# Final attention layer: row sums of the last weight tile moved from GpSimd to TensorE, with extra clock-keeping matmuls

A Trainium2 kernel in raw Bass, reviewed for correctness before it was run.

## The reference

~~~python
import numpy as np
import jax
import jax.numpy as jnp
def _softmax(x, axis=-1):
    return jax.nn.softmax(x, axis=axis)
def _gelu(x):
    return jax.nn.gelu(x, approximate=True)
def _silu(x):
    return jax.nn.silu(x)
def _sigmoid(x):
    return jax.nn.sigmoid(x)
def _layernorm(x, axis=-1, eps=1e-05):
    m = jnp.mean(x, axis=axis, keepdims=True)
    v = jnp.var(x, axis=axis, keepdims=True)
    return (x - m) / jnp.sqrt(v + eps)
def _scatter_add(tgt, idx, src, axis=0):
    return tgt.at[idx].add(src)
def _segment_sum(src, seg, n):
    return jax.ops.segment_sum(src, seg, n)
kernel_name = 'mk_adj_preln_d4_adj_r2_a3d23a'
def setup_inputs(seed: int=0):
    np.random.seed(seed)
    _w = jnp.asarray
    def _rec_inputs():
        import jax
        import jax.numpy as jnp
        _gk = jax.random.key(seed)
        x = -0.0005963 + 1.001 * jax.random.normal(jax.random.fold_in(_gk, 1), (1354, 256), jnp.float32)
        _w = (1.0 + jnp.arange(1354, dtype=jnp.float32)) ** (-0.5)
        _w = _w / _w.mean()
        _pij = jnp.clip(0.0014771 * _w[:, None] * _w[None, :], 0.0, 1.0)
        _a = jax.random.uniform(jax.random.fold_in(_gk, 2), (1354, 1354)) < _pij
        _af = _a.astype(jnp.float32)
        adj = _af
        return (x, adj)
    x, adj = _rec_inputs()
    def _L0_gnn_setup():
        import jax, jax.numpy as jnp
        import numpy as np
        N = 3072
        D_IN = 256
        D_OUT = 256
        DENSITY = 0.005
        key = jax.random.key(seed)
        ks = jax.random.split(key, 12)
        x = jax.random.normal(ks[0], (N, D_IN), dtype=jnp.float32)
        adj_a = (jax.random.uniform(ks[1], (N, N)) < DENSITY).astype(jnp.float32)
        adj_b = (jax.random.uniform(ks[2], (N, N)) < DENSITY).astype(jnp.float32)
        W_sa = jax.random.normal(ks[3], (D_IN, D_OUT), dtype=jnp.float32) * (1.414 / np.sqrt(D_IN + D_OUT))
        a_sa = jax.random.normal(ks[4], (1, 2 * D_OUT), dtype=jnp.float32) * (1.414 / np.sqrt(1 + 2 * D_OUT))
        stdv = 1.0 / np.sqrt(D_OUT)
        W_gcnb = jax.random.uniform(ks[5], (D_IN, D_OUT), minval=-stdv, maxval=stdv, dtype=jnp.float32)
        b_gcnb = jax.random.uniform(ks[6], (D_OUT,), minval=-stdv, maxval=stdv, dtype=jnp.float32)
        s = 1.0 / np.sqrt(2 * D_IN)
        Wa = jax.random.uniform(ks[7], (1, 2 * D_IN), minval=-s, maxval=s, dtype=jnp.float32)
        ba = jax.random.uniform(ks[8], (1,), minval=-s, maxval=s, dtype=jnp.float32)
        Wb = jax.random.uniform(ks[9], (1, 2 * D_IN), minval=-s, maxval=s, dtype=jnp.float32)
        bb = jax.random.uniform(ks[10], (1,), minval=-s, maxval=s, dtype=jnp.float32)
        return {'x': x, 'adj_a': adj_a, 'adj_b': adj_b, 'W_sa': W_sa, 'a_sa': a_sa, 'W_gcnb': W_gcnb, 'b_gcnb': b_gcnb, 'Wa': Wa, 'ba': ba, 'Wb': Wb, 'bb': bb}
    _L0_gnn_all = _L0_gnn_setup()
    _L0_gnn_in = {k: v for k, v in _L0_gnn_all.items() if k in ('W_sa', 'a_sa', 'W_gcnb', 'b_gcnb', 'Wa', 'ba', 'Wb', 'bb')}
    del _L0_gnn_all
    def _L1_gnn_setup():
        import jax, jax.numpy as jnp
        import numpy as np
        N, F, H = (1536, 256, 4)
        D = F // H
        ALPHA = 0.5
        EPS = 1e-06
        def _batchnorm(x, gamma, beta):
            m = jnp.mean(x, axis=0)
            v = jnp.var(x, axis=0)
            return (x - m) * jax.lax.rsqrt(v + EPS) * gamma + beta
        def _masked_softmax(scores, mask):
            s = jnp.where(mask, scores, -jnp.inf)
            att = jax.nn.softmax(s, axis=-1)
            return jnp.where(mask, att, 0.0)
        def _mlp_block(x, Wm, bm, g, b):
            h = jax.nn.elu(x @ Wm.T + bm) + x
            return _batchnorm(h, g, b)
        key = jax.random.key(seed)
        ks = jax.random.split(key, 12)
        X = jax.random.normal(ks[0], (N, F), dtype=jnp.float32)
        eye = jnp.eye(N, dtype=jnp.float32)
        local = (jax.random.uniform(ks[1], (N, N)) < 32.0 / N).astype(jnp.float32)
        local = jnp.clip(local + eye, 0.0, 1.0)
        longr = (jax.random.uniform(ks[2], (N, N)) < 16.0 / N).astype(jnp.float32)
        longr = jnp.clip(longr + eye, 0.0, 1.0)
        W = jax.random.normal(ks[3], (H, D, D), dtype=jnp.float32) * 0.1
        V = jax.random.normal(ks[4], (H, 2, D, 1), dtype=jnp.float32) * 0.1
        return {'X': X, 'local_pattern': local, 'long_range_pattern': longr, 'W': W, 'V': V, 'enc_bn_gamma': jnp.ones((F,), jnp.float32), 'enc_bn_beta': jnp.zeros((F,), jnp.float32), 'enc_mlp_W': jax.random.normal(ks[5], (F, F), dtype=jnp.float32) * 0.02, 'enc_mlp_b': jnp.zeros((F,), jnp.float32), 'enc_mlp_bn_gamma': jnp.ones((F,), jnp.float32), 'enc_mlp_bn_beta': jnp.zeros((F,), jnp.float32), 'dec_mlp_W': jax.random.normal(ks[6], (F, F), dtype=jnp.float32) * 0.02, 'dec_mlp_b': jnp.zeros((F,), jnp.float32), 'dec_mlp_bn_gamma': jnp.ones((F,), jnp.float32), 'dec_mlp_bn_beta': jnp.zeros((F,), jnp.float32)}
    _L1_gnn_all = _L1_gnn_setup()
    _L1_gnn_in = {k: v for k, v in _L1_gnn_all.items() if k in ('W', 'V', 'enc_bn_gamma', 'enc_bn_beta', 'enc_mlp_W', 'enc_mlp_b', 'enc_mlp_bn_gamma', 'enc_mlp_bn_beta', 'dec_mlp_W', 'dec_mlp_b', 'dec_mlp_bn_gamma', 'dec_mlp_bn_beta')}
    del _L1_gnn_all
    def _L2_gnn_setup():
        import jax, jax.numpy as jnp
        import numpy as np
        N = 8192
        D_IN = 256
        D_OUT = 256
        AVG_DEG = 32.0
        key = jax.random.key(seed)
        k1, k2, k3, k4 = jax.random.split(key, 4)
        p = AVG_DEG / N
        adjacency = (jax.random.uniform(k1, (N, N)) < p).astype(jnp.float32)
        adjacency = jnp.maximum(adjacency, adjacency.T)
        node_degree = jnp.sum(adjacency, axis=1, keepdims=True) + 1.0
        x = jax.random.normal(k2, (N, D_IN), dtype=jnp.float32)
        W = jax.random.normal(k3, (D_IN, D_OUT), dtype=jnp.float32) * (1.0 / np.sqrt(D_IN))
        b = jax.random.normal(k4, (D_OUT,), dtype=jnp.float32) * 0.01
        return {'x': x, 'adjacency': adjacency, 'node_degree': node_degree, 'W': W, 'b': b}
    _L2_gnn_all = _L2_gnn_setup()
    _L2_gnn_in = {k: v for k, v in _L2_gnn_all.items() if k in ('W', 'b')}
    del _L2_gnn_all
    def _L3_gnn_setup():
        import jax, jax.numpy as jnp
        import numpy as np
        N = 4096
        DIN = 256
        DOUT = 256
        TAU = 1.0
        EPS = 1e-08
        NORM_EPS = 1e-08
        key = jax.random.key(seed)
        k1, k2, k3 = jax.random.split(key, 3)
        x = jax.random.normal(k1, (N, DIN), dtype=jnp.float32)
        adj = jax.random.uniform(k2, (N, N), dtype=jnp.float32)
        limit = float(np.sqrt(6.0 / (DIN + DOUT)))
        weight = jax.random.uniform(k3, (DIN, DOUT), dtype=jnp.float32, minval=-limit, maxval=limit)
        bias = jnp.zeros((DOUT,), dtype=jnp.float32)
        return {'x': x, 'adj': adj, 'weight': weight, 'bias': bias}
    _L3_gnn_all = _L3_gnn_setup()
    _L3_gnn_in = {k: v for k, v in _L3_gnn_all.items() if k in ('weight', 'bias')}
    del _L3_gnn_all
    return {'x': x, 'adj': adj, 'L0_gnn_W_sa': _L0_gnn_in['W_sa'], 'L0_gnn_a_sa': _L0_gnn_in['a_sa'], 'L0_gnn_W_gcnb': _L0_gnn_in['W_gcnb'], 'L0_gnn_b_gcnb': _L0_gnn_in['b_gcnb'], 'L0_gnn_Wa': _L0_gnn_in['Wa'], 'L0_gnn_ba': _L0_gnn_in['ba'], 'L0_gnn_Wb': _L0_gnn_in['Wb'], 'L0_gnn_bb': _L0_gnn_in['bb'], 'L1_gnn_W': _L1_gnn_in['W'], 'L1_gnn_V': _L1_gnn_in['V'], 'L1_gnn_enc_bn_gamma': _L1_gnn_in['enc_bn_gamma'], 'L1_gnn_enc_bn_beta': _L1_gnn_in['enc_bn_beta'], 'L1_gnn_enc_mlp_W': _L1_gnn_in['enc_mlp_W'], 'L1_gnn_enc_mlp_b': _L1_gnn_in['enc_mlp_b'], 'L1_gnn_enc_mlp_bn_gamma': _L1_gnn_in['enc_mlp_bn_gamma'], 'L1_gnn_enc_mlp_bn_beta': _L1_gnn_in['enc_mlp_bn_beta'], 'L1_gnn_dec_mlp_W': _L1_gnn_in['dec_mlp_W'], 'L1_gnn_dec_mlp_b': _L1_gnn_in['dec_mlp_b'], 'L1_gnn_dec_mlp_bn_gamma': _L1_gnn_in['dec_mlp_bn_gamma'], 'L1_gnn_dec_mlp_bn_beta': _L1_gnn_in['dec_mlp_bn_beta'], 'L2_gnn_W': _L2_gnn_in['W'], 'L2_gnn_b': _L2_gnn_in['b'], 'L3_gnn_weight': _L3_gnn_in['weight'], 'L3_gnn_bias': _L3_gnn_in['bias']}
def reference(x, adj, L0_gnn_W_sa, L0_gnn_a_sa, L0_gnn_W_gcnb, L0_gnn_b_gcnb, L0_gnn_Wa, L0_gnn_ba, L0_gnn_Wb, L0_gnn_bb, L1_gnn_W, L1_gnn_V, L1_gnn_enc_bn_gamma, L1_gnn_enc_bn_beta, L1_gnn_enc_mlp_W, L1_gnn_enc_mlp_b, L1_gnn_enc_mlp_bn_gamma, L1_gnn_enc_mlp_bn_beta, L1_gnn_dec_mlp_W, L1_gnn_dec_mlp_b, L1_gnn_dec_mlp_bn_gamma, L1_gnn_dec_mlp_bn_beta, L2_gnn_W, L2_gnn_b, L3_gnn_weight, L3_gnn_bias):
    import jax
    import jax.numpy as jnp
    def _L0_gnn_ref(x, adj_a, adj_b, W_sa, a_sa, W_gcnb, b_gcnb, Wa, ba, Wb, bb):
        import jax, jax.numpy as jnp
        import numpy as np
        N = 3072
        D_IN = 256
        D_OUT = 256
        DENSITY = 0.005
        type_sum_a = adj_a @ x
        type_sum_b = adj_b @ x
        attn_a = jax.nn.sigmoid(jnp.concatenate([type_sum_a, x], axis=1) @ Wa.T + ba)
        attn_b = jax.nn.sigmoid(jnp.concatenate([type_sum_b, x], axis=1) @ Wb.T + bb)
        h = x @ W_sa
        Hd = h.shape[1]
        s_left = h @ a_sa[0, :Hd]
        s_right = h @ a_sa[0, Hd:]
        scores = s_left[:, None] + s_right[None, :]
        e = jnp.where(adj_a != 0, jnp.exp(-jax.nn.leaky_relu(scores, 0.01)), 0.0)
        attn = e / (jnp.sum(e, axis=1, keepdims=True) + 1e-05)
        x_a = attn @ h
        x_b = adj_b @ (x @ W_gcnb) + b_gcnb
        return jax.nn.sigmoid(attn_a * x_a + attn_b * x_b)
    def _L1_gnn_ref(X, local_pattern, long_range_pattern, W, V, enc_bn_gamma, enc_bn_beta, enc_mlp_W, enc_mlp_b, enc_mlp_bn_gamma, enc_mlp_bn_beta, dec_mlp_W, dec_mlp_b, dec_mlp_bn_gamma, dec_mlp_bn_beta):
        import jax, jax.numpy as jnp
        import numpy as np
        N, F, H = (1536, 256, 4)
        D = F // H
        ALPHA = 0.5
        EPS = 1e-06
        def _batchnorm(x, gamma, beta):
            m = jnp.mean(x, axis=0)
            v = jnp.var(x, axis=0)
            return (x - m) * jax.lax.rsqrt(v + EPS) * gamma + beta
        def _masked_softmax(scores, mask):
            s = jnp.where(mask, scores, -jnp.inf)
            att = jax.nn.softmax(s, axis=-1)
            return jnp.where(mask, att, 0.0)
        def _mlp_block(x, Wm, bm, g, b):
            h = jax.nn.elu(x @ Wm.T + bm) + x
            return _batchnorm(h, g, b)
        n = X.shape[0]
        Xh = X.reshape(n, H, D).transpose(1, 0, 2)
        Xw = jnp.einsum('hnd,hde->hne', Xh, W)
        f1 = jnp.einsum('hnd,hd->hn', Xw, V[:, 0, :, 0])
        f2 = jnp.einsum('hnd,hd->hn', Xw, V[:, 1, :, 0])
        sig = jax.nn.sigmoid(f1[:, :, None] + f2[:, None, :])
        lmask = (local_pattern != 0)[None]
        gmask = (long_range_pattern != 0)[None]
        local_att = _masked_softmax(local_pattern[None] * sig, lmask)
        long_att = _masked_softmax(long_range_pattern[None] * sig, gmask)
        att = ALPHA * long_att + (1.0 - ALPHA) * local_att
        Xa = jnp.einsum('hij,hjd->hid', att, Xw)
        Xc = Xa.transpose(1, 0, 2).reshape(n, F)
        Xn = _batchnorm(Xc, enc_bn_gamma, enc_bn_beta)
        emb = _mlp_block(Xn, enc_mlp_W, enc_mlp_b, enc_mlp_bn_gamma, enc_mlp_bn_beta)
        Yh = emb.reshape(n, H, D).transpose(1, 0, 2)
        Y = jnp.einsum('hij,hjd->hid', att, Yh)
        Y = jnp.einsum('hnd,hed->hne', Y, W)
        Yc = Y.transpose(1, 0, 2).reshape(n, F)
        Yc = jax.nn.elu(Yc)
        out = _mlp_block(Yc, dec_mlp_W, dec_mlp_b, dec_mlp_bn_gamma, dec_mlp_bn_beta)
        return out
    def _L2_gnn_ref(x, adjacency, node_degree, W, b):
        import jax, jax.numpy as jnp
        import numpy as np
        N = 8192
        D_IN = 256
        D_OUT = 256
        AVG_DEG = 32.0
        n = adjacency.shape[0]
        a_hat = adjacency + jnp.eye(n, dtype=adjacency.dtype)
        dinv = jax.lax.rsqrt(node_degree)
        a_norm = dinv * a_hat * dinv
        pooled = a_norm @ x + x
        return jax.nn.relu(pooled @ W + b)
    def _L3_gnn_ref(x, adj, weight, bias):
        import jax, jax.numpy as jnp
        import numpy as np
        N = 4096
        DIN = 256
        DOUT = 256
        TAU = 1.0
        EPS = 1e-08
        NORM_EPS = 1e-08
        h = x @ weight
        norm = jnp.linalg.norm(h, axis=1, keepdims=True)
        h_norm = h / jnp.maximum(norm, NORM_EPS)
        sim = h_norm @ h_norm.T
        attn_logits = sim / TAU + jnp.log(adj + EPS)
        attn = jax.nn.softmax(attn_logits, axis=1)
        out = attn @ h + bias
        return out
    deg = jnp.maximum((adj != 0).astype(jnp.float32).sum(-1), 1.0)
    h = jnp.maximum(_layernorm(x, axis=-1), 0.0)
    x = x + _L0_gnn_ref(h, adj, adj, L0_gnn_W_sa, L0_gnn_a_sa, L0_gnn_W_gcnb, L0_gnn_b_gcnb, L0_gnn_Wa, L0_gnn_ba, L0_gnn_Wb, L0_gnn_bb)
    h = jnp.maximum(_layernorm(x, axis=-1), 0.0)
    x = x + _L1_gnn_ref(h, adj, adj, L1_gnn_W, L1_gnn_V, L1_gnn_enc_bn_gamma, L1_gnn_enc_bn_beta, L1_gnn_enc_mlp_W, L1_gnn_enc_mlp_b, L1_gnn_enc_mlp_bn_gamma, L1_gnn_enc_mlp_bn_beta, L1_gnn_dec_mlp_W, L1_gnn_dec_mlp_b, L1_gnn_dec_mlp_bn_gamma, L1_gnn_dec_mlp_bn_beta)
    h = jnp.maximum(_layernorm(x, axis=-1), 0.0)
    x = x + _L2_gnn_ref(h, adj, deg[..., None], L2_gnn_W, L2_gnn_b)
    h = jnp.maximum(_layernorm(x, axis=-1), 0.0)
    x = x + _L3_gnn_ref(h, adj, L3_gnn_weight, L3_gnn_bias)
    return x
_drawn_inputs = setup_inputs
def setup_inputs(seed=0):
    import zlib
    import numpy as np
    out = dict(_drawn_inputs(seed))
    spreads = {'L1_gnn_enc_bn_gamma': (1.0, 0.2),
     'L1_gnn_enc_bn_beta': (0.0, 2.0),
     'L1_gnn_enc_mlp_b': (0.0, 0.8),
     'L1_gnn_enc_mlp_bn_gamma': (1.0, 0.2),
     'L1_gnn_enc_mlp_bn_beta': (0.0, 0.1),
     'L1_gnn_dec_mlp_b': (0.0, 0.8),
     'L1_gnn_dec_mlp_bn_gamma': (1.0, 0.2),
     'L1_gnn_dec_mlp_bn_beta': (0.0, 0.1),
     'L3_gnn_bias': (0.0, 0.1)}
    factors = {'L0_gnn_a_sa': 32.68, 'L0_gnn_b_gcnb': 8.0, 'L0_gnn_Wa': 4.963, 'L2_gnn_b': 8.0}
    for name, (base, spread) in spreads.items():
        noise = np.random.default_rng([zlib.crc32(name.encode()), seed]).standard_normal(out[name].shape)
        drawn = base * np.exp(spread * noise) if base else spread * noise
        out[name] = jnp.asarray(drawn.astype(out[name].dtype))
    for name, factor in factors.items():
        out[name] = (out[name] * factor).astype(out[name].dtype)
    return out
~~~

## The kernel before

This version passed the check below.

Parts that the change does not touch are left out, as marked.

~~~python
from contextlib import ExitStack
import concourse.bass as bass
from concourse import mybir
F32 = mybir.dt.float32
F16 = mybir.dt.float16
ALU = mybir.AluOpType
ACT = mybir.ActivationFunctionType
AX_X = mybir.AxisListType.X
ds = bass.ds
P = 128
LN_EPS = 1e-5
BN_EPS = 1e-6
L0_EPS = 1e-5
ADJ_EPS = 1e-8
NORM_EPS = 1e-8
def gnn_stack(nc, x_in, adj_t, weights, blocks, cols, rows, out):
    N = out.shape[0]
    D = out.shape[1]
    T = -(-N // P)
    NP = T * P
    W = adj_t.shape[1]
    NC = 3
    C = W // NC
    LAST = N - (T - 1) * P
    F = D // P
    H = 4
    DH = D // H
    RING = 4
# ... lines 29 to 33 left out
    NR = 3 * D + 2
    with ExitStack() as ctx:
        def sb(name, width, dt=F32):
            return ctx.enter_context(nc.sbuf_tensor("sb_" + name, [P, width], dt))
        def sem(name):
            return ctx.enter_context(nc.semaphore(name))
# ... lines 40 to 58 left out
        DG = D + 2
# ... lines 60 to 90 left out
        ps = ctx.enter_context(nc.psum_tensor("ps", [P, 8, 512], F32))
# ... lines 92 to 97 left out
        TR = -(-T // 2)
        NCONST = 11
        spill = nc.dram_tensor("spill", [2 * T * P, W], F32, kind="Internal").ap()
        def fm(a, width=NP):
            return a[:, :].rearrange("p (f n) -> p f n", f=F)
        def chunks(a, f=0, width=NP):
            return a[:, f * width:f * width + W].rearrange("p (c n) -> p c n", c=NC)
        adj_ld = [sem(f"adj_loaded{j}") for j in range(T)]
# ... lines 106 to 148 left out
        X_CUTS = (0, 4, 8, T)
        CD = 4
# ... lines 151 to 153 left out
        HALVES = ((0, CD), (CD, T))
# ... lines 155 to 161 left out
        MISC = ([("frow", hd, c) for hd in range(H) for c in range(NC)]
                + [(k, pr, c) for pr in range(2) for k, n in (("sums", 2), ("spread", NC)) for c in range(n)])
        ER = -(-T // 4)
        SR = DH + 1
        ST = 512 // SR
        N0, NE, ND, N3 = T, H * T, 2 * T, T
        B0, BE, BD, B3 = 0, N0, N0 + NE, N0 + NE + ND
        def node_block(a, f, q):
            return a[:, :].rearrange("p (t d) -> p t d", d=D)[:, 4 * q:min(4 * q + 4, T), f * P:(f + 1) * P]
        def bank_block(bank, q):
            k = min(4, T - 4 * q)
            return ps[:, bank, 0:k * P].rearrange("p (t d) -> p t d", d=P)
        def by_node(dst, bank, k):
            for c0, c1_, nu in ((0, ER - 1, 4), (ER - 1, ER, T - 4 * (ER - 1))):
                yield (dst[:, 4 * c0:4 * (c1_ - 1) + nu].rearrange("p (c u) -> p c u", u=nu),
# ... lines 177 to 179 left out
        def _(sp):
            for k in range(3):
                a, b = X_CUTS[k], X_CUTS[k + 1]
                sp.dma_start(x[:, a * D:b * D].rearrange("p (t d) -> p t d", d=D),
                             x_in[a * P:b * P, :].rearrange("(t p) d -> p t d", p=P)).then_inc(x_ld[k], 16)
            def load_w(dst, src, s):
                sp.dma_start(dst.rearrange("p (f n) -> p f n", f=F),
                             src.rearrange("(f p) n -> p f n", p=P)).then_inc(s, 16)
            load_w(a2, cols["a2"], w0_loaded)
            load_w(wt[:, W_SA_T * F * D:(W_SA_T + 1) * F * D], weights[W_SA_T], w0_loaded)
# ... lines 190 to 205 left out
            for hd in range(H):
                if hd % 2:
                    with sp.Fori(0, T) as j:
                        sp.wait_ge(tile_masked, BE + hd * T + j + 1)
                        sp.sem_inc(ring_saved, 1)
                    continue
                for j in range(T):
                    slot = (BE + hd * T + j) % RING
                    sp.wait_ge(tile_masked, BE + hd * T + j + 1)
                    sp.dma_start(spill[k * P:(k + 1) * P, :], ring[:, slot * W:(slot + 1) * W])\
                      .then_inc(saved[k % 2], 16)
# ... lines 217 to 238 left out
        def _(pool):
# ... lines 240 to 248 left out
            pool.affine_select(out=epsv[:, T - 1:T], in_=epsv[:, T - 1:T], compare_op=ALU.is_ge, fill=0.0,
                               base=LAST - 1, pattern=[[0, 1]], channel_multiplier=-1).then_inc(consts, 1)
            pool.memset(ones[:, :], 1.0).then_inc(consts, 1)
            pool.memset(ones16[:, :], 1.0).then_inc(consts, 1)
            pool.memset(mhalf[:, :], -0.5).then_inc(consts, 1)
# ... lines 254 to 265 left out
            def batch_power(k, blocks_=range(F)):
                for f in blocks_:
                    pool.wait_ge(bn_var, F * k + f + 1)
                    pool.tensor_tensor(bnv[:, f:f + 1], bnv[:, f:f + 1], mhalf[:, 0:1], ALU.pow).then_inc(bn_pow, 1)
            def node_values(j, base):
                pool.wait_ge(tile_used, base + j - 1)
                pool.tensor_copy(vs[:, ds((j % 2) * D, D)], h[:, ds(j * D, D)]).then_inc(vs_ready, 1)
            def sum_weights(j, base, before):
                pool.wait_ge(tile_masked, base + j + 1)
                pool.wait_ge(tile_summed, before + j)
                pool.tensor_tensor(s_acc[:, 0:W], s_acc[:, 0:W], ring[:, ds(((base + j) % RING) * W, W)],
                                   ALU.add).then_inc(tile_summed, 1)
            norm_power(0)
            pool.memset(s_acc[:, :], 0.0).then_inc(accs_zero, 1)
            pool.memset(d_acc[:, :], 0.0).then_inc(accs_zero, 1)
            pool.wait_ge(accs_zero, 2)
            def sum_adjacency(j):
                pool.tensor_tensor(d_acc[:, 0:W], d_acc[:, 0:W], at[:, ds(j * W, W)],
                                   ALU.add).then_inc(tile_summed, 1)
                pool.wait_ge(tile_summed, j + 1)
            with pool.Fori(0, CD) as j:
                pool.wait_ge(cast_dve, j + 1)
                sum_adjacency(j)
            with pool.Fori(CD, T) as j:
                pool.wait_ge(cast_act, j - CD + 1)
                sum_adjacency(j)
            pool.wait_ge(h_done, T)
            for j in range(2):
                pool.tensor_copy(vs[:, j * D:(j + 1) * D], h[:, j * D:(j + 1) * D]).then_inc(vs_ready, 1)
                sum_weights(j, B0, T)
            with pool.Fori(2, T) as j:
                node_values(j, B0)
                sum_weights(j, B0, T)
            norm_power(1)
            pool.wait_ge(tile_used, B0 + N0)
            link(pool.memset(vs[:, :], 1.0))
            pool.wait_ge(h_done, 2 * T)
            for hd in range(H):
                with pool.Fori(0, T) as j:
                    pool.wait_ge(tile_used, BE + hd * T + j - 1)
                    pool.tensor_copy(vs[:, ds(((hd * T + j) % 2) * P + (hd % 2) * (2 * P + DH), DH)],
                                     h[:, ds(j * D + hd * DH, DH)]).then_inc(vs_ready, 1)
            batch_power(0)
            def pair_values(pr, j):
                pool.tensor_copy(vs[:, ds(((pr * T + j) % 2) * P, P)],
                                 h[:, ds(j * D + pr * P, P)]).then_inc(vs_ready, 1)
            batch_power(1, (0,))
            pool.wait_ge(emb_act, ER)
            pool.wait_ge(tile_used, BE + NE)
            for j in range(2):
                pair_values(0, j)
            batch_power(1, (1,))
            for pr in range(2):
                if pr == 1:
                    pool.wait_ge(emb_dve, ER)
                with pool.Fori(2 * (1 - pr), T) as j:
                    pool.wait_ge(tile_used, BD + pr * T + j - 1)
                    pair_values(pr, j)
            batch_power(2)
            norm_power(2)
            pool.wait_ge(tile_used, BD + ND)
            pool.memset(s_acc[:, :], 0.0).then_inc(tile_summed, 1)
            norm_power(3)
            for k, (a, b) in enumerate(HALVES):
                pool.wait_ge(nrm_done, k + 1)
                pool.tensor_tensor(nsum[:, a:b], n2[:, a:b], mhalf[:, a:b], ALU.pow).then_inc(nrm_pow, 1)
            pool.wait_ge(hn_copied, T)
            pool.wait_ge(tile_used, B3)
            with pool.Fori(0, T) as j:
                node_values(j, B3)
                sum_weights(j, B3, 2 * T + 1)
        @block.scalar
        def _(act):
            act.preload_act_table(ACT.Exp)
            act.wait_ge(consts, NCONST)
            def norm_apply(layer, halves=(0, 1), split=False):
                for k in halves:
                    a, b = HALVES[k]
                    act.wait_ge(lnpow, 2 * layer + k + 1)
                    for t in range(a, b):
                        act.activation(h[:, t * D:(t + 1) * D], x[:, t * D:(t + 1) * D], ACT.Relu,
                                       bias=nmr[:, t:t + 1], scale=rstd[:, t:t + 1]).then_inc(h_done, 1)
                    if split:
                        act.wait_ge(h_done, T * layer + b)
                        act.activation(h_hi[:, a * D:b * D], h[:, a * D:b * D], ACT.Copy).then_inc(h16_hi, 1)
            def copy_aggregate(done, count, dst):
                act.wait_ge(done, count)
                act.activation(chunks(dst), ps[:, 0:NC, 0:C], ACT.Copy).then_inc(agg_copied, 1)
            norm_apply(0, split=True)
            for j in range(CD, T):
                if j == CD + 3:
                    act.wait_ge(srow_mm, 1)
                    act.activation(chunks(frow, 0, W), ps[:, 2:2 + NC, 0:C], ACT.Copy).then_inc(srow_copied, 1)
                act.wait_ge(adj_ld[j], 16)
                act.activation(at[:, j * W:(j + 1) * W], landing[j], ACT.Copy).then_inc(cast_act, 1)
            act.wait_ge(r3_copied, 8)
            def score_exp(j):
                act.wait_ge(tile_arg, j + 1)
                act.wait_ge(r3_copied, 8)
                act.activation(ring[:, ds((j % RING) * W, W)], tt[:, ds((j % 2) * W, W)], ACT.Exp,
                               bias=srt[:, ds(j, 1)], scale=-1.0).then_inc(tile_exp, 1)
            act.wait_ge(cast_dve, CD)
            with act.Fori(0, RING) as j:
                score_exp(j)
            copy_aggregate(agg_done, 1, ga)
            act.wait_ge(xb_added, 2 * T)
            act.activation(gates, gates, ACT.Tanh, scale=0.5).then_inc(gate_tanh, 1)
            with act.Fori(0, T) as t:
                act.wait_ge(gate_attn, 1)
                act.activation(xb[:, ds(t * D, D)], xb[:, ds(t * D, D)], ACT.Copy,
                               scale=attn[:, ds(t + T, 1)]).then_inc(xb_scaled, 1)
            with act.Fori(RING, T) as j:
                act.wait_ge(tile_used, j - RING + 1)
                act.wait_ge(tile_summed, T + j - RING + 1)
                score_exp(j)
            copy_aggregate(tile_used, B0 + T, gb)
            for r in range(TR):
                act.wait_ge(np_mixed, min(2 * r + 2, T))
                e = e_pair[r % 2][:, 0:min(2, T - 2 * r) * D]
                act.activation(e, e, ACT.Tanh, scale=0.5).then_inc(np_act, 1)
            norm_apply(1)
# ... lines 387 to 389 left out
            def exp(base, m):
                act.wait_ge(tile_tanh, base - BE + m + 1)
                act.wait_ge(tile_used, base + m - RING + 1)
                act.wait_ge(ring_saved, BE + NE if base == BD else base + m - RING + 1)
                act.wait_ge(f2_copied, 2 * H)
                act.activation(ring[:, ds(((base + m) % RING) * W, W)], tt[:, ds((m % 3) * W, W)], ACT.Exp,
                               scale=0.5).then_inc(tile_exp, 1)
            def tiles(base, a, b, head_of, node_of):
                with act.Fori(a, b) as m:
                    act.wait_ge(tile_exp, base + m - 1)
                    if base == BE:
# ... lines 401 to 403 left out
                    exp(base, m)
            def batch_affine(k, dst, src):
                act.wait_ge(bn_cols, F * k + 1)
                act.activation(chunks(dst), src, ACT.Identity, bias=bnv[:, 2 * F:2 * F + 1],
                               scale=bnv[:, F:F + 1]).then_inc(aff_act, 1)
            def elu_exp_part(n, f, nbias, ready, count):
# ... lines 410 to 440 left out
            SPLIT = T + 6
# ... lines 442 to 462 left out
            with act.Fori(0, T) as j:
                act.wait_ge(tile_used, B3 + j - RING + 1)
                act.wait_ge(tile_summed, 2 * T + 1 + j - RING + 1)
                for c in range(NC):
                    act.wait_ge(sim_mm, NC * j + c + 1)
# ... lines 468 to 472 left out
        def _(dve):
# ... lines 474 to 508 left out
            def copy_aggregate(done, count, dst):
                dve.wait_ge(done, count)
                dve.tensor_copy(chunks(dst, 1), ps[:, NC:2 * NC, 0:C]).then_inc(agg_copied, 1)
            def copy_rows(n, bank):
                dve.wait_ge(rows_mm, n)
                for a, b, w in ((0, 32 * (ER - 1), 512), (32 * (ER - 1), 96, NP - 512 * (ER - 1))):
                    dve.tensor_copy(row_buf[a:b, 0:w], ps[a:b, bank, 0:w]).then_inc(rows_copied, 1)
            def on_diagonal(values, done):
                for j in range(T):
                    d = at[:, j * W + j * P:j * W + min((j + 1) * P, W)]
# ... lines 519 to 567 left out
            def mask(n, j):
                dve.wait_ge(tile_exp, n + 1)
                w = ring[:, ds((n % RING) * W, W)]
                dve.tensor_tensor(w, w, at[:, ds(j * W, W)], ALU.mult).then_inc(tile_masked, 1)
            dve.wait_ge(cast_act, min(3, T - CD))
            score_arg(0)
            with dve.Fori(1, RING + 1) as j:
# ... lines 575 to 656 left out
            for hd in range(H):
                for d, v in by_node(f2[:, hd * T:(hd + 1) * T], 2, 2 * hd + 1):
                    dve.tensor_scalar(d, v, 0.5, None, ALU.mult).then_inc(f2_copied, 1)
            def masks(first, j0, j1):
                with dve.Fori(j0, j1) as j:
                    mask(first + j, j)
# ... lines 663 to 691 left out
            for hd in range(H):
# ... lines 693 to 708 left out
                else:
                    masks(first, 3, T)
            def batch_stats(k, f, src, gamma, beta):
                for c in range(NC):
                    last = dve.bn_stats(bnst[:, (f * NC + c) * 6:(f * NC + c + 1) * 6], src(c, min(C, N - c * C)))
# ... lines 714 to 721 left out
                dve.tensor_tensor(b, col(beta, f), b, ALU.subtract).then_inc(bn_cols, 1)
            def batch_affine(k, dst, src):
                dve.wait_ge(bn_cols, F * k + 2)
                dve.tensor_scalar(chunks(dst, 1), src, bnv[:, F + 1:F + 2], bnv[:, 2 * F + 1:2 * F + 2],
# ... lines 726 to 772 left out
            masks(BD + T, 7, T)
            dve.wait_ge(tile_masked, BD + ND)
            on_diagonal(deg1, diag_added)
            average(1)
# ... lines 777 to 783 left out
            for r in range(TR):
                dve.wait_ge(tr_done, 2 * TR + r + 1)
                a, b = 2 * r * D, min(2 * r + 2, T) * D
                dve.tensor_tensor(x[:, a:b], x[:, a:b], ps[:, 6 + r % 2, 0:b - a], ALU.add).then_inc(tr_copied, 1)
                if r:
# ... lines 789 to 794 left out
            def l2_scale(r):
                dve.wait_ge(np_mm, TR + r + 1)
                for u in range(min(2, T - 2 * r)):
                    dve.scalar_tensor_tensor(e_pair[r % 2][:, u * D:(u + 1) * D], ps[:, r % 4, u * D:(u + 1) * D],
                                             dinv[:, 2 * r + u:2 * r + u + 1], rowv[:, R_L2B:R_L2B + D], ALU.mult,
                                             ALU.add).then_inc(np_mixed, 1)
            l2_scale(0)
            for r in range(TR):
# ... lines 803 to 806 left out
                if r:
                    round_stats(3, r - 1)
                a, k = 2 * r * D, min(2, T - 2 * r) * D
                dve.wait_ge(np_mixed, T + min(2 * r + 2, T))
                dve.scalar_tensor_tensor(x[:, a:a + k], e_pair[r % 2][:, 0:k], 0.0, x[:, a:a + k], ALU.max,
                                         ALU.add).then_inc(np_done, 1)
# ... lines 813 to 836 left out
            for r in range(TR):
                if r == 2:
                    unit_rows(1)
                dve.wait_ge(hi_done, r + 1)
                k = min(2, T - 2 * r)
                hi = fm(h_hi)[:, :, 2 * r * P:(2 * r + k) * P]
                dve.tensor_tensor(fm(h_lo)[:, :, 2 * r * P:(2 * r + k) * P],
                                  ps[:, 6 + r % 2, 0:F * 2 * P].rearrange("p (f n) -> p f n", f=F)[:, :, 0:k * P],
                                  hi, ALU.subtract).then_inc(tr_copied, 1)
            dve.wait_ge(agg_done, 2)
            dve.wait_ge(diag_added, T)
            on_diagonal(ndeg1, diag_removed)
            dve.wait_ge(diag_removed, T)
            with dve.Fori(0, T) as j:
                dve.wait_ge(sim_exp, NC * j + NC)
                w = ring[:, ds(((B3 + j) % RING) * W, W)]
                dve.scalar_tensor_tensor(w, at[:, ds(j * W, W)], epsv[:, ds(j, 1)], w, ALU.add, ALU.mult)\
                   .then_inc(tile_masked, 1)
            dve.tensor_tensor(x[:, :].rearrange("p (t d) -> p t d", d=D), x[:, :].rearrange("p (t d) -> p t d", d=D),
                              rowv[:, R_L3B:R_L3B + D].unsqueeze(1).to_broadcast([P, T, D]), ALU.add)\
               .then_inc(bias_done, 1)
            copy_rows(4, 6)
            dve.wait_ge(cols_mm, 4)
            for d, v in by_node(rs, 7, 0):
                link(dve.tensor_scalar(d, v, 1e-30, None, ALU.max))
            link(dve.reciprocal(rs, rs))
            copy_aggregate(tile_used, B3 + T, ga)
            dve.wait_ge(bias_done, 1)
            for t in range(T):
                dve.wait_ge(tr_done, 5 * TR + t // 2 + 1)
                a = (t % 2) * D
                last = dve.scalar_tensor_tensor(x[:, t * D:(t + 1) * D], ps[:, 6 + (t // 2) % 2, a:a + D],
                                                rs[:, t:t + 1], x[:, t * D:(t + 1) * D], ALU.mult, ALU.add)
                last.then_inc(np_done, 1)
        @block.tensor
        def _(pe):
            pe.wait_ge(consts, NCONST)
            def weight(i, f):
                return wt[:, (i * F + f) * D:(i * F + f + 1) * D]
            def to_feature_major(batch, src, ready, base):
                for r in range(TR):
                    if batch and r:
                        keep_clock(1, 5)
                    pe.wait_ge(ready, base + min(2 * r + 2, T))
                    if r >= 2:
                        pe.wait_ge(tr_copied, batch * TR + r - 1)
                    for f in range(F):
                        for u in range(min(2, T - 2 * r)):
                            a = (2 * r + u) * D + f * P
                            last = pe.transpose(ps[:, 6 + r % 2, f * 2 * P + u * P:f * 2 * P + (u + 1) * P],
                                                src[:, a:a + P], ident[:, :])
                    last.then_inc(tr_done, 1)
            def to_node_major(batch, src):
                for r in range(TR):
                    if r >= 2:
                        if batch == 5:
                            pe.wait_ge(np_done, 2 * TR + 2 * (r - 1))
                        else:
                            pe.wait_ge(tr_copied, batch * TR + r - 1)
                    for u in range(min(2, T - 2 * r)):
                        for f in range(F):
                            a = f * NP + (2 * r + u) * P
                            last = pe.transpose(ps[:, 6 + r % 2, u * D + f * P:u * D + (f + 1) * P],
                                                src[:, a:a + P], ident[:, :])
                    last.then_inc(tr_done, 1)
            def node_product(dst, src, t, rhs, n):
                for f in range(F):
                    last = pe.matmul(dst, src[:, f * NP + t * P:f * NP + (t + 1) * P], rhs(f)[:, 0:n],
                                     start=f == 0, stop=f == F - 1)
                return last
            def keep_clock(n, bank):
                with pe.Fori(0, n):
                    for _ in range(2):
                        pe.matmul(ps[:, bank, 384:512], ident[:, :], ident[:, :], start=True, stop=True)
            def node_rows(bank, src, values):
                for f, v in enumerate(values):
                    for c in range(ER):
                        w = min(512, NP - 512 * c)
                        last = pe.matmul(ps[32 * c:32 * c + 32, bank, 0:w], v,
                                         src[:, f * NP + 512 * c:f * NP + 512 * c + w], start=f == 0,
                                         stop=f == len(values) - 1)
                last.then_inc(rows_mm, 1)
            def node_columns(n, bank):
                pe.wait_ge(rows_copied, 2 * n)
                for u in range(4):
                    k = 32 * len(range(u, T, 4))
                    last = pe.transpose(ps[:, bank, u * 96:u * 96 + k], row_buf[0:k, u * P:(u + 1) * P],
                                        ident[0:k, 0:k])
                last.then_inc(cols_mm, 1)
            def aggregate(k):
                def tile(j, start, stop):
                    for f in range(F):
                        for part in (h_hi, h_lo):
                            for c in range(NC):
                                last = pe.matmul(ps[:, f * NC + c, 0:C], part[:, ds(j * D + f * P, P)],
                                                 at[:, ds(j * W + c * C, C)], start=start and part is h_hi,
                                                 stop=stop and part is h_lo)
                    return last
                pe.wait_ge(h16_done, k + 1)
                tile(0, True, False)
                with pe.Fori(1, CD) as j:
                    tile(j, False, False)
                pe.wait_ge(h16_done, k + 2)
                with pe.Fori(CD, T - 1) as j:
                    if k == 0:
                        pe.wait_ge(cast_act, j - CD + 1)
                        pe.wait_ge(cast_dve, CD)
                    tile(j, False, False)
                if k == 0:
                    pe.wait_ge(cast_act, T - CD)
                tile(T - 1, False, True).then_inc(agg_done, 1)
            def weighted(base, vbase):
                def tile(j, slot, start, stop):
                    pe.wait_ge(vs_ready, vbase + j + 1)
                    pe.wait_ge(tile_masked, base + j + 1)
                    for f in range(F):
                        for c in range(NC):
                            last = pe.matmul(ps[:, f * NC + c, 0:C], vs[:, slot * D + f * P:slot * D + (f + 1) * P],
                                             ring[:, ds(((base + j) % RING) * W + c * C, C)], start=start, stop=stop)
                    last.then_inc(tile_used, 1)
                return tile
# ... lines 958 to 965 left out
            pe.wait_ge(tr_copied, TR)
            node_rows(7, ht, [r3[:, f * 32:(f + 1) * 32] for f in range(F)])
            pe.wait_ge(cb_ready, F)
            for c in range(NC):
# ... lines 970 to 985 left out
            tile = weighted(B0, 0)
            tile(0, 0, True, False)
            with pe.Fori(1, T - 2, 2) as j:
                tile(j, 1, False, False)
                tile(j + 1, 0, False, False)
            tile(T - 2, 1, False, False)
            pe.wait_ge(tile_summed, 2 * T)
            pe.wait_ge(xb_added, 2 * T)
            node_rows(6, s_acc, [ones[:, 0:32]])
            for t in range(T):
                pe.matmul(ps[:, 7, 384 + t:385 + t], d_acc[:, t * P:(t + 1) * P], ones16[:, 0:1], start=True, stop=True)
            tile(T - 1, 0, False, True)
            node_columns(2, 7)
            def node_products(src, i, read_before):
                for r in range(TR):
                    if r >= 4:
                        pe.wait_ge(np_mixed, read_before + 2 * (r - 3))
                    for u in range(min(2, T - 2 * r)):
                        last = node_product(ps[:, r % 4, u * D:(u + 1) * D], src, 2 * r + u, lambda f: weight(i, f), D)
                    last.then_inc(np_mm, 1)
            pe.wait_ge(agg_copied, 4)
            node_products(gb, W_SA, 0)
            keep_clock(8, 5)
            pe.wait_ge(w_loaded, 16 * NWR)
            pe.wait_ge(np_mixed, T)
# ... lines 1011 to 1033 left out
            def gather_sums(pr):
                pe.wait_ge(head_copied, 4 * pr + 4 if pr == 0 else 2 * H - 1)
                for k in range(2):
                    b = misc("sums", pr, k)
# ... lines 1038 to 1055 left out
            for hd in range(H):
# ... lines 1057 to 1059 left out
                def enc_tile(j, par, start, stop):
                    n = hd * T + j
                    pe.wait_ge(vs_ready, T + n + 1)
                    pe.wait_ge(tile_masked, BE + n + 1)
                    for c in range(NC):
                        last = pe.matmul(ps[:, b * NC + c, 0:C], vs[:, (b * 2 + par) * P:(b * 2 + par + 1) * P],
# ... lines 1066 to 1104 left out
            mlp_part(MLP_E, 0, 0)
            pe.wait_ge(misc_read, len(MISC))
            keep_clock(4, 7)
            pe.wait_ge(aff_dve, 1)
# ... lines 1109 to 1111 left out
            def embedding_to_node_major(f):
                for q in range(ER):
                    n = f * ER + q
                    if n >= 2:
                        pe.wait_ge(emb_act, min(n - 1, ER))
                        if n > ER + 1:
                            pe.wait_ge(emb_dve, n - 1 - ER)
# ... lines 1119 to 1125 left out
            for pr in range(2):
                def dec_tile(j, u, start, stop):
                    n, s = pr * T + j, pr * T + u
                    pe.wait_ge(vs_ready, T + NE + n + 1)
                    pe.wait_ge(loaded[s % 2], 16 * (n // 2 + 1))
                    pe.wait_ge(tile_masked, BD + n + 1)
                    for b, tile_ in ((0, back[:, s % RING * W:(s % RING + 1) * W]),
                                     (1, ring[:, (BD + s) % RING * W:((BD + s) % RING + 1) * W])):
                        for c in range(NC):
                            last = pe.matmul(ps[b * DH:(b + 1) * DH, pr * NC + c, 0:C],
                                             vs[:, s % 2 * P + b * DH:s % 2 * P + (b + 1) * DH],
                                             tile_[:, c * C:(c + 1) * C], start=start, stop=stop)
                    last.then_inc(tile_used, 1)
                dec_tile(0, 0, True, False)
                if pr == 1:
                    pe.wait_ge(norm_dec, 1)
                    project(W_BD_T, 0)
                with pe.Fori(1, 9, RING) as j:
                    for u in range(RING):
                        dec_tile(j + u, 1 + u, False, False)
                if pr == 0:
                    pe.wait_ge(aff_dve, 2)
                    embedding_to_node_major(1)
                else:
                    pe.wait_ge(dec_ready, 1)
                    mlp_part(MLP_D, 0, 0)
                dec_tile(9, 9, False, False)
                dec_tile(10, 10, False, True)
            pe.wait_ge(norm_dec, 2)
            project(W_BD_T, 1)
            pe.wait_ge(emb_dve, ER)
            keep_clock(6, 7)
            pe.wait_ge(dec_ready, F)
            mlp_part(MLP_D, 1, 0).then_inc(mlp_mm, 1)
            mlp_part(MLP_D, 0, 1)
            mlp_part(MLP_D, 1, 1).then_inc(mlp_mm, 1)
            keep_clock(24, 7)
            pe.wait_ge(aff_act, 3)
            pe.wait_ge(aff_dve, 3)
            to_node_major(2, ht)
            pe.wait_ge(tr_copied, 3 * TR)
            keep_clock(8, 7)
            pe.wait_ge(diag_added, T)
            aggregate(2)
            pe.wait_ge(agg_copied, 6)
            node_products(ga, W_L2, T)
            keep_clock(10, 7)
            to_feature_major(3, h, h_done, 3 * T)
            pe.wait_ge(tr_copied, 4 * TR)
            for t in range(T):
                if t >= 2:
                    pe.wait_ge(hn_copied, t - 1)
                node_product(ps[:, t % 2, 0:D], ht, t, lambda f: weight(W_L3, f), D).then_inc(hn_mm, 1)
            to_feature_major(4, ga, hn_done, 0)
            pe.wait_ge(tr_copied, 5 * TR)
            def similarity(j):
                for c in range(NC):
                    if c < 2:
                        pe.wait_ge(sim_exp, NC * j + c - 1)
                    else:
                        pe.wait_ge(sim_exp, NC * j + 1)
                    pairs = [(a, b, f) for a, b in ((h_hi, h_hi), (h_hi, h_lo), (h_lo, h_hi)) for f in range(F)]
                    for k, (a, b, f) in enumerate(pairs):
                        if k == 0:
                            pe.wait_ge(tr_copied, 5 * TR)
                        last = pe.matmul(psf[:, ds((6 + (j + c) % 2) * 512, C)], a[:, ds(f * NP + j * P, P)],
                                         b[:, f * NP + c * C:f * NP + (c + 1) * C], start=k == 0,
                                         stop=k == len(pairs) - 1)
                    last.then_inc(sim_mm, 1)
            def similarity_first():
                for c in range(NC):
                    if c == 2:
                        pe.wait_ge(sim_exp, 1)
                    pairs = [(a, b, f) for a, b in ((h_hi, h_hi), (h_hi, h_lo), (h_lo, h_hi)) for f in range(F)]
                    for k, (a, b, f) in enumerate(pairs):
                        last = pe.matmul(ps[:, 6 + c % 2, 0:C], a[:, f * NP:f * NP + P],
                                         b[:, f * NP + c * C:f * NP + (c + 1) * C], start=k == 0,
                                         stop=k == len(pairs) - 1)
                    last.then_inc(sim_mm, 1)
            tile = weighted(B3, T + NE + ND)
            similarity_first()
            similarity(1)
            tile(0, 0, True, False)
            with pe.Fori(1, T - 2, 2) as j:
                similarity(j + 1)
                tile(j, 1, False, False)
                similarity(j + 2)
                tile(j + 1, 0, False, False)
            similarity(T - 1)
            tile(T - 2, 1, False, False)
            pe.wait_ge(tile_summed, 3 * T + 1)
            node_rows(6, s_acc, [ones[:, 0:32]])
            tile(T - 1, 0, False, True)
            node_columns(4, 7)
            pe.wait_ge(agg_copied, 8)
            to_node_major(5, ga)
def kernel(**inputs):
    import numpy as np
    import concourse.bacc as bacc
    from concourse.bass_utils import run_bass_kernel_spmd
    a = {k: np.ascontiguousarray(v) for k, v in inputs.items()}
    n, d = a["x"].shape
    tiles = -(-n // P)
    width = -(-n // 3) * 3
    heads, dh = a["L1_gnn_W"].shape[:2]
    def zeros(*shape):
        return np.zeros(shape, np.float32)
    x = zeros(tiles * P, d)
    x[:n] = a["x"]
    adj_t = zeros(tiles * P, width)
    adj_t[:n, :n] = a["adj"].T
    bd, bdt, vb = zeros(d, P), zeros(d, P), zeros(d, 2 * heads)
    for i in range(heads):
        rows_, c = slice(i * dh, (i + 1) * dh), (i % 2) * dh
        bd[rows_, c:c + dh] = a["L1_gnn_W"][i]
        bdt[rows_, c:c + dh] = a["L1_gnn_W"][i].T
        vb[rows_, 2 * i] = a["L1_gnn_V"][i, 0, :, 0]
        vb[rows_, 2 * i + 1] = a["L1_gnn_V"][i, 1, :, 0]
    mats = [a["L0_gnn_W_sa"], a["L0_gnn_W_sa"].T, a["L1_gnn_enc_mlp_W"].T,
            a["L1_gnn_dec_mlp_W"].T, a["L2_gnn_W"], a["L3_gnn_weight"]]
    wa, wb, asa = a["L0_gnn_Wa"][0], a["L0_gnn_Wb"][0], a["L0_gnn_a_sa"][0]
    names = ["enc_bn_gamma", "enc_bn_beta", "enc_mlp_b", "enc_mlp_bn_gamma", "enc_mlp_bn_beta",
             "dec_mlp_b", "dec_mlp_bn_gamma", "dec_mlp_bn_beta"]
    arrays = {
        "in_x": x, "in_adj_t": adj_t, "in_mats": np.ascontiguousarray(np.stack(mats)),
        "in_blocks": np.ascontiguousarray(np.stack([bd, bdt])),
        "in_a2": np.ascontiguousarray(np.stack([asa[:d], asa[d:]], 1)),
        "in_wg": np.concatenate([a["L0_gnn_W_gcnb"], np.stack([wa[:d], wb[:d]], 1)], 1),
        "in_wr": np.ascontiguousarray(np.stack([wa[d:], wb[d:]], 1)),
        "in_vb": vb,
        "in_colv": np.ascontiguousarray(np.stack([a["L1_gnn_" + k] for k in names], 1)),
        "in_rows": np.concatenate([a["L0_gnn_b_gcnb"], a["L2_gnn_b"], a["L3_gnn_bias"], a["L0_gnn_ba"],
                                   a["L0_gnn_bb"]])[None],
    }
    nc = bacc.Bacc("TRN2", target_bir_lowering=False, num_devices=1)
    ap = {k: nc.dram_tensor(k, v.shape, mybir.dt.from_np(v.dtype), kind="ExternalInput").ap()
          for k, v in arrays.items()}
    out = nc.dram_tensor("out_0", (n, d), F32, kind="ExternalOutput").ap()
# ... lines 1264 to 1267 left out
~~~

## The change

The softmax denominators of the last layer were summed tile by tile on GpSimd into `s_acc`, and TensorE could reduce `s_acc` only after the last tile had been added. The new version has GpSimd add only the first T-1 tiles. TensorE reduces that partial sum early and then accumulates the last masked tile straight from its ring slot into the same PSUM rows, which takes one slow GpSimd add off the tail. A few more `keep_clock` matmuls fill waits so that the PE array stays at its fast clock.

~~~diff
--- before.py
+++ after.py
@@ -330,11 +330,12 @@
                 pool.wait_ge(nrm_done, k + 1)
                 pool.tensor_tensor(nsum[:, a:b], n2[:, a:b], mhalf[:, a:b], ALU.pow).then_inc(nrm_pow, 1)
             pool.wait_ge(hn_copied, T)
             pool.wait_ge(tile_used, B3)
-            with pool.Fori(0, T) as j:
+            with pool.Fori(0, T - 1) as j:
                 node_values(j, B3)
                 sum_weights(j, B3, 2 * T + 1)
+            node_values(T - 1, B3)
         @block.scalar
         def _(act):
             act.preload_act_table(ACT.Exp)
             act.wait_ge(consts, NCONST)
@@ -875,9 +876,9 @@
                 return wt[:, (i * F + f) * D:(i * F + f + 1) * D]
             def to_feature_major(batch, src, ready, base):
                 for r in range(TR):
                     if batch and r:
-                        keep_clock(1, 5)
+                        keep_clock(3 if r == 2 else 1, 5)
                     pe.wait_ge(ready, base + min(2 * r + 2, T))
                     if r >= 2:
                         pe.wait_ge(tr_copied, batch * TR + r - 1)
                     for f in range(F):
@@ -907,16 +908,17 @@
             def keep_clock(n, bank):
                 with pe.Fori(0, n):
                     for _ in range(2):
                         pe.matmul(ps[:, bank, 384:512], ident[:, :], ident[:, :], start=True, stop=True)
-            def node_rows(bank, src, values):
+            def node_rows(bank, src, values, first=True, more=False, width=NP):
                 for f, v in enumerate(values):
                     for c in range(ER):
-                        w = min(512, NP - 512 * c)
+                        w = min(512, width - 512 * c)
                         last = pe.matmul(ps[32 * c:32 * c + 32, bank, 0:w], v,
-                                         src[:, f * NP + 512 * c:f * NP + 512 * c + w], start=f == 0,
-                                         stop=f == len(values) - 1)
-                last.then_inc(rows_mm, 1)
+                                         src[:, f * width + 512 * c:f * width + 512 * c + w],
+                                         start=first and f == 0, stop=not more and f == len(values) - 1)
+                if not more:
+                    last.then_inc(rows_mm, 1)
             def node_columns(n, bank):
                 pe.wait_ge(rows_copied, 2 * n)
                 for u in range(4):
                     k = 32 * len(range(u, T, 4))
@@ -1212,12 +1214,16 @@
                 similarity(j + 2)
                 tile(j + 1, 0, False, False)
             similarity(T - 1)
             tile(T - 2, 1, False, False)
-            pe.wait_ge(tile_summed, 3 * T + 1)
-            node_rows(6, s_acc, [ones[:, 0:32]])
+            pe.wait_ge(tile_summed, 3 * T)
+            node_rows(6, s_acc, [ones[:, 0:32]], more=True)
+            pe.wait_ge(tile_masked, B3 + T)
+            a = (B3 + T - 1) % RING * W
+            node_rows(6, ring[:, a:a + W], [ones[:, 0:32]], first=False, width=W)
             tile(T - 1, 0, False, True)
             node_columns(4, 7)
+            keep_clock(5, 6)
             pe.wait_ge(agg_copied, 8)
             to_node_major(5, ga)
 def kernel(**inputs):
     import numpy as np
~~~

## The check

The check is the build for the chip, then a run in the instruction-level simulator with its race detector on. The run must end, and the outputs must be finite and agree with the reference within bounds. The ways it can end:

A. it passes
B. a data race: two accesses to the same memory (SBUF, PSUM or DRAM) that nothing orders, a PSUM bank conflict among them
C. a semaphore race: a wait that different increments can meet, or an increment or clear that is not ordered with a wait and can change what the wait sees
D. deadlock or hang: instructions wait on each other for ever, whether the build finds the cycle, the simulator stops, or the run times out
E. NaN or inf turns up in an output or on the way
F. wrong values: finite, but they differ from the reference by more than the check allows
G. a read of memory that was never written or still holds another tile's data, or an access out of bounds
H. the build refuses the kernel: no space, an operand or instruction that the hardware rules do not allow, or a check of the builder such as low-precision accumulation
I. the chip stops the program with an error

## The review, before the run

The sizes are N = 1354, T = 11, NP = 1408, W = 1356, C = 452, NC = 3, RING = 4, ER = 3 and B3 = 11 + 44 + 22 = 77.

**Semaphore counts: safe.**
- `tile_summed` gets T from the adjacency, T from layer 0, 1 from the memset and now T-1 from the last layer, which makes 3T = 33. PE waits for `3 * T`.
- ACT's largest wait is 2T+1+10-4+1 = 30.
- `node_values(T - 1, B3)` still raises `vs_ready` for the last tile, and its wait on `tile_used` protects the `vs` slot.
- `rows_mm` rises once for the pair of calls, because only the call without `more` increments it. `copy_rows(4, 6)` therefore still fits.

**Ring slot: safe.** `(B3 + T - 1) % RING * W` is 87 % 4 = 3, times W. This is the slot the DVE masks last. `pe.wait_ge(tile_masked, B3 + T)` orders the read, and nothing refills the slot.

**Accumulation: safe.** The first pass sets start on three separate quadrants of bank 6. The second pass adds 512, 512 and 332 columns with no start. Columns 332 to 383 of the third block keep the sums over the zeroed tail of `s_acc`, so they are finite. Nothing else on PE writes bank 6 between the passes.

**Types and shapes: safe.** The ring is copied by a `sp` DMA into an F32 `spill`, so it is F32 like `s_acc`. Slicing an access pattern again is already done elsewhere in the kernel.

**`keep_clock`: safe.** `keep_clock(5, 6)` follows `node_columns(4, 7)`, whose `rows_copied` wait puts it after the DVE's reads of bank 6. The three trips on bank 5 repeat an existing instruction at an existing place.

**Bank 6 at the first `node_rows`: doubtful.** The similarity chunks use bank `6 + (j + c) % 2`. For j = T-1 = 10, chunks 0 and 2 are in bank 6 and chunk 1 is in bank 7. ACT reads each chunk for the exponential and raises `sim_exp`. Its read of chunk 2 raises the count to 33.

What PE has observed before it writes bank 6 again is the following:
- `similarity(T - 1)` waits for `sim_exp` 29, 30 and 31. The last of these covers only chunk 0 of tile 10.
- `tile(T - 2, ...)` waits for `tile_masked` 87, which is tile 9 masked. That mask waited for `sim_exp` 30.
- `pe.wait_ge(tile_summed, 3 * T)` means GpSimd has added tile 9, which again rests on `tile_masked` 87.
- GpSimd's `vs_ready` rests on `tile_used`, which is PE's own progress.

None of these implies `sim_exp` 33. `node_rows(6, s_acc, [ones[:, 0:32]], more=True)` then writes partitions 0 to 95 of bank 6 with start set. ACT's read of `[P, C]` in that bank, from `similarity(T - 1)` chunk 2, is unordered against it.

The old wait for `3 * T + 1` included the sum of tile 10. That sum needed tile 10 masked, and so `sim_exp` 33, which closed this hazard. The new wait that implies it, `pe.wait_ge(tile_masked, B3 + T)`, stands after the first write.

In time, ACT probably finishes first, because `tile(T - 2)` and the GpSimd add lie in between. The values may therefore come out right, but a detector that follows semaphore order should still report the pair. The Trainium skill's PSUM page says that TensorE writing a bank and quadrant while ScalarE reads it is a collision error and is not arbitrated.

The place that deserves the least trust is this first `node_rows(6, ...)` under the weaker wait. Moving the `tile_masked` wait above it, or waiting for `sim_exp` NC*T, would repair it.

Chances: A 9%, B 84%, C 1%, D 1%, E 1%, F 1%, G 1%, H 2%, I 0%.

Forecast: B

## The result

The version failed with a data race.

~~~text
PsumBankConflict: PSUM bank conflict (core 0): Activation READ(ps) and the earlier PE WRITE(ps) both use PSUM bank 6, partitions 0-31, and nothing orders them: the earlier instruction is PE instruction #1425 and engine Activation is only synchronized with PE instructions through #1418. Two engines may not access one 2048-byte PSUM bank within the same 32-partition quadrant at the same time, reads included and whether or not their bytes overlap (here partitions 0-31 on PE and 0-127 on Activation): the bank is one single-ported RAM per partition and the hardware does not arbitrate. On trn2 the NEFF runs to completion and NRT reports TRAINIUM_NC_ERROR_TYPE_PSUM_COLLISION (NRT_EXEC_COMPLETED_WITH_ERR, code 1004), a colliding read can return corrupted data and a colliding Activation or DVE write is mostly dropped; measured for every pairing of a PE write, an Activation read or write and a DVE read or write in one block, clean across quadrants and across banks. Order the two with a semaphore wait, or put them on different banks. (neuron-cc's scheduler fences such pairs, in a pass concourse does not run; Tile serializes the accesses to each PSUM bank.)
Prior Instruction I-4743 :  PE Matmult wait:S[tile_summed]>=33 out=[dt.float32@ps_set+3072:[[4096, 32], [1, 512]]] in=[dt.float32@sb_shared_set+2816:[[5632, 128], [1, 512]], dt.float32@sb_ones_set:[[128, 128], [1, 32]]] start_tensor_calc=True stop_tensor_calc=False tile_size=(128, 32) tile_position=(0, 0) 
Current Instruction I-1284 : ACT Activation out=[dt.float32@sb_ring_set:R[Activation_tmp_1282][[5424, 128], [1, 452]]] in=[dt.float32@ps_set:R[Activation_tmp_1276][[4096, 128], [1, 452]], 0, 1, 0] func=ActivationFunctionType.Exp  update:S[sim_exp]++1
~~~

## The repair

A later version passed the same check. Against the failing version:

~~~diff
--- before.py
+++ after.py
@@ -1210,18 +1210,19 @@
             tile(0, 0, True, False)
             with pe.Fori(1, T - 2, 2) as j:
                 similarity(j + 1)
                 tile(j, 1, False, False)
                 similarity(j + 2)
                 tile(j + 1, 0, False, False)
             similarity(T - 1)
             tile(T - 2, 1, False, False)
             pe.wait_ge(tile_summed, 3 * T)
+            pe.wait_ge(sim_exp, NC * T)
             node_rows(6, s_acc, [ones[:, 0:32]], more=True)
             pe.wait_ge(tile_masked, B3 + T)
             a = (B3 + T - 1) % RING * W
             node_rows(6, ring[:, a:a + W], [ones[:, 0:32]], first=False, width=W)
             tile(T - 1, 0, False, True)
             node_columns(4, 7)
             keep_clock(5, 6)
             pe.wait_ge(agg_copied, 8)
             to_node_major(5, ga)
~~~

## Why

The fault is in the tail of `@block.tensor`. The change lowered the wait before the row sums from `3 * T + 1` to `pe.wait_ge(tile_summed, 3 * T)`. That wait protected the input `s_acc`, and it also kept PE off PSUM bank 6 while ACT was still reading scores there. The lower count keeps only the first protection.

The numbers are T = 11, NC = 3, B3 = 77. `similarity(T - 1)` writes chunk c of tile 10 to bank `6 + (j + c) % 2`, so chunks 0 and 2 go to bank 6 and chunk 1 to bank 7. ACT turns each chunk into an exponential and raises `sim_exp`. The DVE's `dve.wait_ge(sim_exp, NC * j + NC)` shows three increments per tile, so the read of chunk 2 of tile 10 is complete at 33.

Before the change the chain was closed. `tile_summed` at 34 required GpSimd to add tile 10. That add waited for `tile_masked` 88, and mask 88 waited for `sim_exp` 33.

After the change, `tile_summed` at 33 covers tiles 0 to 9 only. The add of tile 9 rests on `tile_masked` 87, which rests on `sim_exp` 30. PE's own waits in `similarity(T - 1)` are 29, 30 and 31. Nothing PE has waited for implies 32 or 33. The next line, `node_rows(6, s_acc, [ones[:, 0:32]], more=True)`, writes bank 6 on partitions 0 to 95. The wait that would imply 33, `pe.wait_ge(tile_masked, B3 + T)`, stands below it.

The message fits. The prior instruction is a PE matmult that waits for `tile_summed` at 33 and writes 32 partitions and 512 columns at element 3072, which is 6 times 512: block 0 of bank 6. The current one is an `Exp` on ACT that updates `sim_exp`.

The numbers fit chunk 2. If the count runs over matmuls, the six of `tile(T - 2, ...)` are #1419 to #1424. #1418 is then the last matmul of chunk 2, for which ACT waits through `sim_mm`, and #1425 is the first of `node_rows`.

The repair is the single added line `pe.wait_ge(sim_exp, NC * T)`, ahead of the first `node_rows`. It holds PE until ACT has finished all 33 reads, so the write follows ACT's last read of scores in bank 6. This is a true ordering and not a silenced check. It does not bring back the wait for GpSimd's last add, because ACT's exponential comes before both the mask and that add.

The repaired version keeps the split accumulation, `width`, the shortened GpSimd loop, both `keep_clock` changes and the read of the ring slot, and it passes. None of them had to be undone.

Moving the `tile_masked` wait above the first `node_rows` would also order the pair, at the cost of starting the partial sum later; not run.

The report prints no times, so it does not settle how far apart the two accesses were. Only block 0 is named. Blocks 1 and 2 write partitions 32 to 95 of the same bank and lacked the same ordering.

## On a chip

Yes, if the two accesses overlap: the Trainium skill's PSUM page says that a TensorE write and a ScalarE read in one bank and quadrant are not arbitrated, that the run ends with status 1004, and that the read can return wrong data. If the PE write came wholly first, the code shows that ACT would exponentiate row sums instead of scores on the partitions written, 0 to 95 if all three blocks came first. Nothing shown says how often either would happen on a chip.

## The review in hindsight

The forecast and the place were right. The deciding step was to list what PE had observed before its first row-sum write to bank 6 (`sim_exp` 29, 30 and 31, then `tile_masked` 87 and `tile_summed` 33) and to find that none of it implies `sim_exp` 33. The review also saw that the old count of `3 * T + 1` had carried this ordering through the mask of tile 10. One of its two proposed repairs, waiting for `sim_exp` NC*T, is the line the later version added.

One sentence has less support than the rest: "In time, ACT probably finishes first". No durations were worked out for it. The tool lists the PE write as the prior instruction and the ACT read as the current one, without times, so the run does not bear the guess out. The forecast did not depend on it.

## What to carry to other kernels

When a wait is lowered or moved so that work can start earlier, list everything the old count implied through other engines, including who had finished reading the output bank. Check the first write to a reused PSUM bank against each other engine's last access to that bank and quadrant, with the final semaphore value counted out. A later wait that implies the ordering does not cover a write that stands above it.
